# A change to a kernel

A Trainium2 kernel in raw Bass. Each change is traced through the code before it is run; then its result is given, and at the end why.

## The inputs

From the reference program:

~~~python
kernel_name = 'mk_macaron_d2_jaxref_r8_38a9f0'
~~~

The reference program's inputs, by name, type and shape:

~~~text
L0_attn_x: float32 [4, 512, 128]
L0_attn_w_attn: float32 [256, 128]
L0_attn_b_attn: float32 [256]
L0_attn_w_k2: float32 [128, 128]
L0_attn_b_k2: float32 [128]
L0_attn_w_proj: float32 [128, 128]
L0_attn_b_proj: float32 [128]
L0_ffn_W1: float32 [512, 128]
L0_ffn_b1: float32 [512]
L0_ffn_W2: float32 [128, 512]
L0_ffn_b2: float32 [128]
L1_attn_W_attn: float32 [128, 384]
L1_attn_b_attn: float32 [384]
L1_attn_W_proj: float32 [128, 128]
L1_attn_b_proj: float32 [128]
L1_ffn_Wr: float32 [128, 8]
L1_ffn_W1: float32 [8, 128, 512]
L1_ffn_W2: float32 [8, 512, 128]
~~~

## The kernel

This version passes the check below. Parts that the changes do not touch are left out, as marked.

~~~python
from contextlib import ExitStack
import numpy as np
import concourse.bass as bass
from concourse import mybir
F32 = mybir.dt.float32
F32R = mybir.dt.float32r
BF16 = mybir.dt.bfloat16
I32 = mybir.dt.int32
ALU = mybir.AluOpType
ACT = mybir.ActivationFunctionType
AX = mybir.AxisListType
P = 128
D = 128
B, T = 4, 512
NT = T // P
H, HD = 16, 8
HL = 4
NS = H // HL
VW = 32
FF = 512
NF = FF // P
E, CAP = 8, B * T // 8
LG = 256
FE = 512
NG = CAP // P
NTOK = B * T
LN_EPS = 1e-5
DEN_EPS = 1e-6
SCALE = 1.0 / np.sqrt(HD)
MA_SCALE = SCALE * 0.02
NPAIR = NT * (NT + 1) // 2
# ... lines 32 to 34 left out
def constants():
    p = np.arange(P)[:, None]
    f = np.arange(P)[None, :]
    parts = {
# ... lines 39 to 47 left out
        "down": np.broadcast_to(np.tile(np.arange(E, 0, -1.0), NT), (P, NT * E)),
        "slot_base": np.broadcast_to(np.tile(CAP * np.arange(E), NT), (P, NT * E)),
# ... lines 50 to 58 left out
var_eps rstd normed xt_mm xt_ready ffn_h ffn_act ffn_out ffn_base ffn_x x_in
qkv_mm proj_evac split_hi split_lo q_kept k_kept q_stacked k_stacked ma_q ma_k1 ma_k2 ma_k ma_hi ma_lo
mq_kept mk_kept mq_stacked mk_stacked ka_t_mm ka_tok v_aug smax_mm smax_red max_red max_t max_t_evac
max_rows st_mm exp_done pv_mm y_evac y_t rcp y_norm v_next err err_pad ma_mm ma_masked kv_mm kv_evac
ym_mm yar_mm yar_evac y_sum proj_mm attn_base attn_x x_kept
# ... lines 64 to 70 stand in the diff
          l1_w, l1_bv, l1_wp, l1_bp, wr, mw1, mw2, consts, out):
    ctx = ExitStack()
    with ctx:
        def sb(name, shape, dt=F32):
            return ctx.enter_context(nc.sbuf_tensor("sb_" + name, shape, dt))
# ... lines 76 to 80 left out
        pair = [psum(f"pair{i}", [P, 2, 512]) for i in range(2)]
        accum = [psum(f"accum{i}", [P, 512]) for i in range(2)]
        turn = [psum(f"turn{i}", [P, 512]) for i in range(2)]
# ... lines 84 to 88 left out
        def const(name):
            a, b = CONST_COLS[name]
            return cst[:, a:b]
        ident = const("ident")
# ... lines 93 to 103 left out
        l1w = sb("l1w", [P, 3 * D])
        l1wp = sb("l1wp", [P, D])
        wr_sb = sb("wr", [P, E])
        cols = sb("cols", [P, NF + 6])
        rows = sb("rows", [P, 4, D])
        x0 = sb("x0", [P, NT, D])
        x1 = sb("x1", [P, NT, D])
        x_base = sb("x_base", [P, NT, D])
        xa = sb("xa", [P, NT, D])
        xb = sb("xb", [P, NT, D])
        xn = [sb(f"xn{i}", [P, NT, D]) for i in range(3)]
        xnT = sb("xnT", [P, T])
        h_act = sb("h_act", [P, NF, T])
# ... lines 117 to 120 left out
        qf = sb("qf", [P, T])
        kf = sb("kf", [P, T])
        tmp = sb("tmp", [P, T])
        yT = sb("yT", [P, T])
        qs = sb("qs", [P, 2, T], F32R)
        ks = sb("ks", [P, 2, T], F32R)
        qaf = sb("qaf", [P, T])
        kaf = sb("kaf", [P, T])
        ka_tok = sb("ka_tok", [P, NT, D])
        with nc.sbuf_tensor("sb_k_pad", [P, H, T], F32R) as k_pad:
# ... lines 131 to 136 left out
        v_aug = sb("v_aug", [P, NT, H, VW])
        e_pad = sb("e_pad", [P, NT, H, VW])
        v_next = sb("v_next", [P, NT, D])
        err = v_next
        work = sb("work", [P, 4, 2, 512])
        y_ar = sb("y_ar", [P, NT, D])
        y_tmp = [sb(f"y_tmp{i}", [P, T]) for i in range(2)]
        kv = sb("kv", [P, NT - 1, D])
        kv1 = v_next[:].rearrange("p t d -> p (t d)")
# ... lines 146 to 148 left out
        rcp = sb("rcp", [P, NT * H])
        r8 = [sb(f"r8_{i}", [P, NT, E]) for i in range(6)]
        r1 = [sb(f"r1_{i}", [P, NT]) for i in range(9)]
        onehot_bf = sb("onehot_bf", [P, NT, E], BF16)
        carry = sb("carry", [P, E])
        spare = sb("spare", [P, NT])
# ... lines 155 to 160 stand in the diff
        yg = spent[:, 2:NT, NG * D:2 * NG * D].rearrange("p n (g d) -> p n g d", d=D)
        def dram(name, shape):
            return nc.dram_tensor(name, shape, F32, kind="Internal").ap()
        q_scr = dram("q_scr", [H, 4, HD, T])
# ... lines 165 to 176 left out
        def stk_rows(buf, hl, n):
            return buf[VW * hl:VW * hl + n].bitcast(F32)
        def bc(ap, n):
            return ap.unsqueeze(1).broadcast_to([P, n, ap.shape[1]])
# ... lines 181 to 187 stand in the diff
        block = ctx.enter_context(nc.Block())
        @block.sync
        def _(sp):
# ... lines 191 to 210 left out
            for hl in range(HL):
                r = VW * hl + 3 * HD
                dst = k_pad[r:r + 1].rearrange("r (s h) t -> r s h t", s=NS)[:, :, hl, :].bitcast(F32)
# ... lines 214 to 261 left out
                sp.dma_start(tile_rows(x_scr, b), xb[:]).then_inc(s["x_kept"], 16)
# ... lines 263 to 273 left out
            def experts(m):
                sp.wait_ge(s["scattered"], 16 * NT * B * (m + 1))
                for e in range(E):
# ... lines 277 to 279 left out
                    src = xe_scr[e * CAP:(e + 1) * CAP].rearrange("(g p) d -> p g d", p=P)
                    sp.dma_start(xg[:, n % 4], src).then_inc(xg_loaded[n % 4], 16)
# ... lines 282 to 284 left out
                answer(m, E - 1)
            def answer(m, e):
                n = E * m + e
                sp.wait_ge(s["ye_evac"], n + 1)
# ... lines 289 to 309 stand in the diff
                sp.wait_ge(s["x_kept"], 32 * B + 16)
                sp.dma_start(xa[:], tile_rows(x_scr, b)).then_inc(s["x_back"], 16)
                hold(sp, s["mixed"], NT * (B + b) + NT)
                sp.dma_start(tile_rows(out, b), xb[:]).then_inc(s["out_done"], 16)
# ... lines 314 to 317 left out
            sp.wait_ge(s["scattered"], 16 * NT * B * 2)
        @block.gpsimd
        def _(pool):
# ... lines 321 to 336 left out
            def rsqrt(r):
                hold(pool, s["moments"], NT * r + NT)
                pool.tensor_scalar(ve[:], mv[:, :, 1], LN_EPS, None, ALU.add).then_inc(s["var_eps"], 1)
                pool.wait_ge(s["var_eps"], r + 1)
                pool.tensor_tensor(rstd[:], ve[:], const("minus_half"), ALU.pow).then_inc(s["rstd"], 1)
            def add_bias(r, x, row, done):
                pool.wait_ge(s["normed"], NT * r + NT)
                pool.tensor_tensor(x[:], x[:], bc(rows[:, row, :], NT), ALU.add).then_inc(done, 1)
            def low(n, full, parts, sem, value):
                pool.wait_ge(sem, value)
                pool.tensor_tensor(parts[:, 1, :], full[:], parts[:, 0, :].bitcast(F32), ALU.subtract).then_inc(n, 1)
            def scatter(r):
                hold(pool, s["rank_j"], r + 1)
                pool.wait_ge(s["pad_zero"], 80)
                for t in range(NT):
                    pool.indirect_dma_start(xe_scr, bass.IndirectOffsetOnAxis(ap=slot[:, t:t + 1], axis=0),
                                            xn[2][:, t, :], None).then_inc(s["scattered"], 16)
            def gather(r, ready):
                for kept in ye_kept:
                    pool.wait_ge(kept, ready)
# ... lines 357 to 368 stand in the diff
                pool.tensor_copy(v_aug[:].rearrange("p t h v -> p (t h) v")[:, :, 0:HD],
                                 xn[1][:].rearrange("p t (h d) -> p (t h) d", d=HD)).then_inc(s["v_aug"], 1)
            def features(b):
# ... lines 372 to 386 stand in the diff
                rsqrt(2 * f)
                add_bias(2 * f, xa, 0, s["ffn_base"])
                if ahead:
# ... lines 390 to 418 stand in the diff
        def _(act):
            def xt(r):
                act.wait_ge(s["xt_mm"], r + 1)
                act.copy(xnT[:], turn[1][:]).then_inc(s["xt_ready"], 1)
            def gelu(f, fb, banks):
                act.wait_ge(s["ffn_h"], NF * f + fb + 1)
                act.activation(h_act[:, fb, :], banks[fb % len(banks)][:], ACT.Gelu,
                               bias=cols[:, fb:fb + 1]).then_inc(s["ffn_act"], 1)
            def router_exp(r):
                act.wait_ge(s["lg_sub"], r + 1)
                act.activation(r8[1][:], r8[0][:], ACT.Exp).then_inc(s["lg_exp"], 1)
            act.wait_ge(s["bias_prep"], 4)
            def front(step, b):
# ... lines 432 to 448 left out
            def features(b):
                act.wait_ge(s["ma_q"], b + 1)
                act.wait_ge(s["q_kept"], 48 * b + 48)
                act.copy(qs[:, 0, :], qaf[:]).then_inc(s["ma_hi"], 1)
                act.wait_ge(s["ma_k"], b + 1)
                act.wait_ge(s["k_kept"], 48 * b + 48)
                act.copy(ks[:, 0, :], kaf[:]).then_inc(s["ma_hi"], 1)
                act.wait_ge(s["ka_t_mm"], b + 1)
                act.copy(ka_tok[:].rearrange("p t d -> p (t d)"), turn[0][:]).then_inc(s["ka_tok"], 1)
# ... lines 458 to 491 left out
            act.wait_ge(s["scattered"], 16 * NT * B)
            def relu_experts(m):
                for e in range(E):
                    n = E * m + e
                    act.wait_ge(s["xg_t"], n + 1)
                    act.copy(y_tmp[n % 2][:, 0:CAP], turn[n % 2][:, 0:CAP]).then_inc(s["xg_evac"], 1)
# ... lines 498 to 525 stand in the diff
            dve.sem_inc(s["x_kept"], 16)
            dve.sem_inc(s["out_done"], 16)
            dve.wait_ge(s["loaded"], 16 * LOADS)
            w2_flat = w2[:].rearrange("p f d -> p (f d)")
            for i, w in enumerate((w1[:], w2_flat)):
                dve.tensor_reduce(wst[:, i:i + 1], w, AX.X, ALU.add, apply_absolute_value=True).then_inc(s["w_abs"], 1)
            dve.wait_ge(s["w_sum"], 1)
            dve.tensor_scalar(wst[:, 2:4], turn[0][:, 0:2], 1.0 / (FF * D), 1e-8, ALU.mult, ALU.max).then_inc(s["w_scale"], 1)
            dve.wait_ge(s["w_scale"], 1)
            dve.tensor_scalar(wst[:, 4:6], wst[:, 2:4], 0.5, None, ALU.mult).then_inc(s["w_half"], 1)
            dve.tensor_scalar(wst[:, 6:8], wst[:, 2:4], -0.5, None, ALU.mult).then_inc(s["w_half"], 1)
# ... lines 537 to 546 left out
            def moments(r, x):
                for t in range(NT):
                    dve.bn_stats(stats[:, t, :], x[:, t, :]).then_inc(s["stats"], 1)
                hold(dve, s["stats"], NT * r + NT)
                for t in range(NT):
                    dve.bn_aggr(mv[:, t, :], stats[:, t, :]).then_inc(s["moments"], 1)
            def normalise(r, x, dst):
                dve.wait_ge(s["rstd"], r + 1)
                for t in range(NT):
                    dve.tensor_scalar(dst[:, t, :], x[:, t, :], mv[:, t, 0:1], rstd[:, t:t + 1],
                                      ALU.subtract, ALU.mult).then_inc(s["normed"], 1)
            def norm(r, x, dst):
                moments(r, x)
                normalise(r, x, dst)
            def flat(a):
                return a[:].rearrange("p t d -> p (t d)")
# ... lines 563 to 568 left out
            def route(r, b):
# ... lines 570 to 612 left out
                dve.tensor_copy(slot_all[:, bass.ds(b * NT, NT)], slot[:]).then_inc(s["rank_i"], 1)
                dve.tensor_scalar(spare[:], spare[:], float(T), None, ALU.add).then_inc(s["rank_b"], 1)
# ... lines 615 to 619 left out
            def front_mid(b):
                f = ffn_of_front(b)
                ffn_x(f, x0, x1)
                moments(2 * f + 1, x1)
# ... lines 624 to 632 stand in the diff
                dve.reciprocal(kaf[:], tmp[:]).then_inc(s["ma_k"], 1)
            def maxima(b, first, last):
                for n in range(first, last):
                    hs, i = n // (NPAIR // 2), 2 * (n % (NPAIR // 2))
# ... lines 637 to 660 left out
            def batch(b, ahead):
# ... lines 662 to 669 left out
                if ahead:
                    dve.wait_ge(s["v_next"], 32 * b + 32)
                    normalise(2 * ffn_of_front(b + 1) + 1, x1, xn[1])
                answers_out(b, 2)
                if ahead:
                    split_hi(b + 1, 0)
                answers_divide(b, 2)
                if ahead:
# ... lines 678 to 683 stand in the diff
                        dve.wait_ge(s["ym_mm"], NT * b + (n - 4) // 2 + 1)
                    dve.tensor_tensor(work[:, n % 4].rearrange("p a (h q) -> p (a h) q", h=HL),
                                      pair[n % 2][:].rearrange("p a (h q) -> p (a h) q", h=HL),
                                      bc(const("key_before"), 2 * HL), ALU.mult).then_inc(s["ma_masked"], 1)
                    if n % 2 == 1 and n // 2 < NT - 1:
                        dve.wait_ge(s["kv_mm"], (NT - 1) * b + n // 2 + 1)
                        dve.tensor_tensor(kv[:, n // 2, :], turn[0][:, 0:D], const("same_head"), ALU.mult).then_inc(s["kv_evac"], 1)
                dve.wait_ge(s["ym_mm"], NT * b + NT)
                dve.wait_ge(s["yar_evac"], b + 1)
                dve.scalar_tensor_tensor(out=yT[:], in0=accum[0][:], scalar=SCALE, in1=y_tmp[0][:],
                                         op0=ALU.mult, op1=ALU.add).then_inc(s["y_sum"], 1)
                if ahead:
                    maxima(b + 1, 0, 1)
                f = ffn_of_tail(b)
                dve.wait_ge(s["proj_mm"], b + 1)
                dve.wait_ge(s["attn_base"], b + 1)
                dve.tensor_tensor(flat(xa), accum[1][:], flat(x_base), ALU.add).then_inc(s["attn_x"], 1)
# ... lines 701 to 707 stand in the diff
                dve.wait_ge(s["x_kept"], 16 * b + 16)
                ffn_x(f, xa, xb)
                moments(2 * f + 1, xb)
                if ahead:
                    maxima(b + 1, 12, 13)
                else:
                    dve.wait_ge(s["scattered"], 16 * NT * b)
# ... lines 715 to 718 left out
                route(b, b)
            front_in(0)
            front_mid(0)
# ... lines 722 to 728 stand in the diff
                batch(b, True)
            batch(B - 1, False)
            def relu_experts(m):
                for e in range(E):
                    n = E * m + e
                    dve.wait_ge(s["h_mm"], n + 1)
                    dve.tensor_scalar(work[:, n % 2, 1, :], pair[n % 2][:, 1, :], 0.0, None, ALU.max).then_inc(s["h_relu_v"], 1)
                    dve.wait_ge(s["ye_mm"], n + 1)
# ... lines 737 to 800 stand in the diff
                return pe.matmul(dst, lhsT, rhs, start=start, stop=stop, skip_group_check=True)
            def tile(a, t):
                return a[:, t * P:(t + 1) * P]
            def turn_tiles(dst, src):
# ... lines 805 to 807 left out
            def xt(r, x):
                pe.wait_ge(s["normed"], NT * r + NT)
                turn_tiles(turn[1], x).then_inc(s["xt_mm"], 1)
# ... lines 811 to 824 left out
            def route(r, ln):
                pe.wait_ge(s["xt_ready"], ln + 1)
                for t in range(NT):
                    last = mm(accum[0][:, LG + t * E:LG + (t + 1) * E], tile(xnT, t), wr_sb[:])
                last.then_inc(s["lg_mm"], 1)
                pe.wait_ge(s["top_onehot"], r + 1)
                for t in range(NT):
                    dst = accum[0][:, t * E:(t + 1) * E]
                    mm(dst, before_bf[:], onehot_bf[:, t, :], stop=t == 0)
                    for before in range(t):
                        mm(dst, ones_bf[:], onehot_bf[:, before, :], start=False, stop=before == t - 1)
                for t in range(NT):
                    last = mm(accum[0][:, NT * E:NT * E + E], ones_bf[:], onehot_bf[:, t, :], start=t == 0, stop=t == NT - 1)
                last.then_inc(s["rank_mm"], 1)
                pe.wait_ge(s["rank_c"], 2 * r + 2)
# ... lines 840 to 843 left out
            def front(step, b):
# ... lines 845 to 851 left out
                elif step == 7:
                    pe.wait_ge(s["xt_ready"], 2 * f + 2)
                    mm(accum[1][:], tile(wqk, 0), xnT[:]).then_inc(s["qkv_mm"], 1)
                elif step == 8:
                    mm(turn[1][:], tile(wqk, 1), xnT[:]).then_inc(s["qkv_mm"], 1)
# ... lines 857 to 863 stand in the diff
                last.then_inc(s["ka_t_mm"], 1)
            pairs = [(qt, kt) for qt in range(NT) for kt in range(qt + 1)]
            def max_scores(b, first, last_n):
# ... lines 867 to 869 left out
                for n in range(first, last_n):
                    hs, i = n // (NPAIR // 2), 2 * (n % (NPAIR // 2))
                    if n >= 2:
                        pe.wait_ge(s["smax_red"], NS * NPAIR // 2 * b + n - 1)
                    for a in range(2):
                        qt, kt = pairs[i + a]
                        dst = pair[n % 2][:, a, :]
# ... lines 877 to 886 left out
            def batch(b, ahead):
                def scores(n):
                    hs, kt = n // NT, n % NT
                    w = T - P * kt
                    for pr in range(2):
                        u = 2 * n + pr
                        if u >= 2:
                            pe.wait_ge(s["exp_done"], 2 * NS * NT * b + u - 1)
                        for a in range(2):
                            dst = pair[u % 2][:, a, :]
                            mm(dst[:, 0:w], tile(k_pad[:, HL * hs + 2 * pr + a, :], kt), q_stk[:, hs, kt * P:T], stop=False)
                            last = mm(dst[:, 0:P], ident_bf[:], add_k_bf[:], start=False)
                        last.then_inc(s["st_mm"], 1)
                def answers(n):
                    hs, kt = n // NT, n % NT
                    w = T - P * kt
                    pe.wait_ge(s["exp_done"], 2 * NS * NT * b + 2 * n + 2)
                    if kt == 0 and hs >= 1:
                        pe.wait_ge(s["y_evac"], NS * b + hs)
                    for hl in range(HL):
                        last = mm(accum[0][VW * hl:VW * hl + VW, kt * P:T], v_aug[:, kt, HL * hs + hl, :],
                                  work[:, 2 * (n % 2) + hl // 2, hl % 2, 0:w], start=kt == 0, stop=kt == NT - 1)
                    last.then_inc(s["pv_mm"], 1)
# ... lines 910 to 928 left out
                def ma_scores(t):
                    for pr in range(2):
# ... lines 931 to 933 left out
                        for a in range(2):
                            hs = 2 * pr + a
# ... lines 936 to 938 left out
                def ma_answers(t):
                    dst = tile(accum[0], t)
# ... lines 941 to 944 left out
                    for hl in range(HL):
                        for hs in range(NS):
                            last = mm(accum[0][VW * hs:VW * hs + VW, t * P:(t + 1) * P], e_pad[:, t, HL * hs + hl, :],
                                      tile(work[:, (2 * t + hs // 2) % 4, hs % 2, :], hl),
                                      start=t == 0 and hl == 0, stop=hl == HL - 1)
                    last.then_inc(s["ym_mm"], 1)
                pe.wait_ge(s["mq_stacked"], 64 * b + 64)
# ... lines 952 to 959 stand in the diff
                        if t:
                            pe.wait_ge(s["kv_evac"], (NT - 1) * b + t)
                        mm(turn[0][:, 0:D], ka_tok[:, t, :], err[:, t, :], start=t == 0, stop=True).then_inc(s["kv_mm"], 1)
# ... lines 963 to 966 left out
                turn_tiles(turn[1], y_ar).then_inc(s["yar_mm"], 1)
# ... lines 968 to 970 left out
                for t in range(NT):
                    last = mm(tile(accum[1], t), tile(yT, t), wp[:])
# ... lines 973 to 979 stand in the diff
                    pe.wait_ge(s["ka_tok"], b + 2)
                for i in range(NF + 1):
                    ffn_step(f, i, TAIL_BANKS)
                    if ahead:
                        max_scores(b + 1, 4 + 2 * i, 6 + 2 * i)
                xt(2 * f + 1, xn[2])
                if ahead:
                    max_scores(b + 1, 14, NS * NPAIR // 2)
                    max_turn(b + 1)
# ... lines 989 to 995 stand in the diff
            max_turn(0)
            with pe.Fori(0, B - 1) as b:
                batch(b, True)
            batch(B - 1, False)
            def experts(m):
# ... lines 1001 to 1027 left out
                for e in range(E):
                    if e + 1 < E:
                        up(e + 1)
# ... lines 1031 to 1054 stand in the diff
                            pe.wait_ge(s["l1_masked"], 2 * NT * b + n - 1)
                        for a in range(2):
                            hs = 2 * pr + a
# ... lines 1058 to 1064 stand in the diff
                        pe.wait_ge(s["l1_yev"], NT * b + t)
                    for hs in range(NS):
                        if t:
                            mm(tile(accum[0], hs), tile(kv1, hs), tile(qaf, t), stop=False)
                        for hl in range(HL):
# ... lines 1070 to 1096 stand in the diff
    import concourse.bacc as _bacc
    from concourse import mybir as _mybir
# ... lines 1099 to 1123 left out
~~~

## The check

Each version is built for the chip and then run in the instruction-level simulator with its race detector on. The run must end, and the outputs must be finite and agree with the reference within bounds. A version can fail by a data race, a semaphore race, a deadlock, NaN or inf, wrong values, a read of memory that it has not written, or a refusal by the build. The simulator fills memory that was never written with NaN and refuses most reads of bytes that still belong to an earlier tile.

## Change 1, to the kernel above

~~~diff
--- before.py
+++ after.py
@@ -64,7 +64,7 @@
 lg_mm lg_max lg_sub lg_exp top_eq top_cand top_max top_onehot top_sum top_p rank_mm rank_a rank_b rank_c
 rank_d rank_e rank_f rank_g rank_h rank_i rank_j scattered
 xg0 xg1 xg2 xg3 xg_t xg_evac h_mm h_relu_a h_relu_v ye_mm ye_evac ye_kept0 ye_kept1
-gate_in idx_in gathered x_back mixed l1_mm l1_relu l1_min l1_exp l1_feat l1_hi l1_lo l1_v
+gate_in idx_in gathered x_back mixed l1_mm l1_z l1_min l1_exp l1_feat l1_hi l1_lo l1_v l1_vaug l1_qaf
 l1_kt l1_ktok l1_qkept l1_kkept l1_qstk l1_kstk l1_s l1_masked l1_kv l1_kvev l1_y l1_yev l1_yt l1_den l1_rcp l1_yn
 l1_y1t l1_y1ev l1_out l1_base l1_x out_done consts_bf bias_prep""".split()
 def build(nc, x_in, bias_cols, w_attn_t, w_k2_t, w_proj_t, b_proj, w1_t, w2_t, b2,
@@ -155,6 +155,8 @@
         slot = sb("slot", [P, NT], I32)
         slot_all = sb("slot_all", [P, NTOK // P], I32)
         gate_all = sb("gate_all", [P, NTOK // P])
+        slot_in = sb("slot_in", [P, NT], I32)
+        q_feat, v_new = h_act[:, 0, :], h_act[:, 1, :]
         spent = e_pad[:].rearrange("p t h v -> p t (h v)")
         xg = spent[:, :, 0:NG * D].rearrange("p n (g d) -> p n g d", d=D)
         ye = spent[:, 0:2, NG * D:2 * NG * D].rearrange("p n (g d) -> p n g d", d=D)
@@ -181,7 +183,11 @@
         def ffn_of_front(b):
             return 0 if isinstance(b, int) and b == 0 else 2 * b - 1
         def ffn_of_tail(b):
-            return 2 * B - 1 if isinstance(b, int) else 2 * b + 2
+            return 2 * B - 1 if isinstance(b, int) and b == B - 1 else 2 * b + 2
+        def norm_of_entry(b):
+            return 4 * B + ffn_of_front(b)
+        def norm_of_exit(b):
+            return 4 * B + ffn_of_tail(b)
         def hold(eng, sem, value):
             eng.wait_ge(sem, value)
             eng.sem_inc(s["held"], 1)
@@ -289,21 +295,32 @@
                 dst = ye_scr[e * CAP:(e + 1) * CAP].rearrange("(g p) d -> p g d", p=P)
                 sp.dma_start(dst, ye[:, n % 2]).then_inc(ye_kept[n % 2], 16)
             experts(0)
-            with sp.Fori(0, B) as b:
-                sp.wait_ge(s["x_kept"], 16 * B + 16)
+            def x_in_again(b):
                 sp.dma_start(xa[:], tile_rows(x_scr, b)).then_inc(s["x_back"], 16)
-                sp.wait_ge(s["l1_lo"], 2 * b + 1)
+            def stack_l1(b):
+                hold(sp, s["l1_lo"], 2 * b + 1)
                 stack(qs, mq_scr, s["l1_qkept"], (0, 1, 0))
-                sp.wait_ge(s["l1_lo"], 2 * b + 2)
+                hold(sp, s["l1_lo"], 2 * b + 2)
                 stack(ks, mk_scr, s["l1_kkept"], (0, 0, 1))
-                sp.wait_ge(s["l1_qkept"], 48 * b + 48)
+                hold(sp, s["l1_qkept"], 48 * b + 48)
+                if not (isinstance(b, int) and b == 0):
+                    hold(sp, s["l1_s"], 2 * NT * b)
                 for hl in range(HL):
                     sp.dma_start(pad_rows(qa_pad, hl, 24), heads(mq_scr, hl)).then_inc(s["l1_qstk"], 16)
-                sp.wait_ge(s["l1_kkept"], 48 * b + 48)
+                hold(sp, s["l1_kkept"], 48 * b + 48)
                 for hl in range(HL):
                     sp.dma_start(stk_rows(ka_stk, hl, 24), heads(mk_scr, hl)).then_inc(s["l1_kstk"], 16)
+            def x_out_again(b):
                 hold(sp, s["l1_x"], b + 1)
                 sp.dma_start(tile_rows(x_scr, b), xb[:]).then_inc(s["x_kept"], 16)
+            sp.wait_ge(s["x_kept"], 16 * B + 16)
+            x_in_again(0)
+            stack_l1(0)
+            with sp.Fori(0, B - 1) as b:
+                x_in_again(b + 1)
+                stack_l1(b + 1)
+                x_out_again(b)
+            x_out_again(B - 1)
             experts(1)
             with sp.Fori(0, B) as b:
                 sp.wait_ge(s["mixed"], NT * (B + b))
@@ -357,12 +374,14 @@
                 hold(pool, s["idx_in"], r + 1)
                 for t in range(NT):
                     pool.indirect_dma_start(yg[:, t // 2, t % 2, :], None, ye_scr,
-                                            bass.IndirectOffsetOnAxis(ap=slot[:, t:t + 1], axis=0)).then_inc(s["gathered"], 16)
-            def front(b):
+                                            bass.IndirectOffsetOnAxis(ap=slot_in[:, t:t + 1], axis=0)).then_inc(s["gathered"], 16)
+            def front_first(b):
                 f = ffn_of_front(b)
                 rsqrt(2 * f)
                 add_bias(2 * f, x0, 0, s["ffn_base"])
-                rsqrt(2 * f + 1)
+            def front_second(b):
+                rsqrt(2 * ffn_of_front(b) + 1)
+            def front_third(b):
                 low(s["split_lo"], qf, qs, s["split_hi"], 2 * b + 1)
                 low(s["split_lo"], kf, ks, s["split_hi"], 2 * b + 2)
             def values(b):
@@ -372,15 +391,16 @@
                 low(s["split_lo"], qaf, qs, s["ma_hi"], 2 * b + 1)
                 low(s["split_lo"], kaf, ks, s["ma_hi"], 2 * b + 2)
                 pool.tensor_tensor(x_base[:], x1[:], bc(rows[:, 1, :], NT), ALU.add).then_inc(s["attn_base"], 1)
+            def errors(b, hs):
+                pool.wait_ge(s["y_norm"], NS * b + hs + 1)
+                if hs == 0:
+                    pool.wait_ge(s["v_next"], 32 * b + 32)
+                value, answer = (a[:].rearrange("p t (s h d) -> p s t h d", s=NS, h=HL)[:, hs] for a in (v_next, y_ar))
+                blocks = e_pad[:].rearrange("p t (s h) v -> p s t (h v)", s=NS)[:, hs]
+                dst = bass.AP(e_pad, blocks.offset, [blocks.ap[0], blocks.ap[1], [VW + HD, HL], [1, HD]])
+                pool.tensor_tensor(dst, value, answer, ALU.subtract).then_inc(s["err_pad"], 1)
+                pool.tensor_tensor(value, value, answer, ALU.subtract).then_inc(s["err"], 1)
             def tail(b, ahead):
-                hold(pool, s["y_norm"], NS * b + NS)
-                pool.wait_ge(s["v_next"], 32 * b + 32)
-                pool.tensor_tensor(err[:], v_next[:], y_ar[:], ALU.subtract).then_inc(s["err"], 1)
-                hold(pool, s["err"], b + 1)
-                for hl in range(HL):
-                    dst = e_pad[:].rearrange("p t (s h) v -> p h (t s) v", s=NS)[:, hl, :, HD * hl:HD * hl + HD]
-                    src = err[:].rearrange("p t (s h d) -> p h (t s) d", s=NS, h=HL)[:, hl]
-                    pool.tensor_copy(dst, src).then_inc(s["err_pad"], 1)
                 if ahead:
                     values(b + 1)
                 f = ffn_of_tail(b)
@@ -390,29 +410,50 @@
                     features(b + 1)
                 rsqrt(2 * f + 1)
                 scatter(b)
-            front(0)
+            front_first(0)
+            front_second(0)
+            front_third(0)
             pool.wait_ge(s["zeroed"], 9)
             values(0)
             features(0)
             with pool.Fori(0, B - 1) as b:
-                front(b + 1)
+                front_first(b + 1)
+                errors(b, 0)
+                errors(b, 1)
+                front_second(b + 1)
+                errors(b, 2)
+                front_third(b + 1)
+                errors(b, 3)
                 tail(b, True)
+            for hs in range(NS):
+                errors(B - 1, hs)
             tail(B - 1, False)
             pool.wait_ge(s["rank_b"], 2 * B)
             pool.memset(carry[:], 0.0).then_inc(s["zeroed"], 1)
             pool.tensor_copy(spare[:], const("spare_slot")).then_inc(s["zeroed"], 1)
-            with pool.Fori(0, B) as b:
+            def enter(b):
                 gather(b, 8 * E)
-                rsqrt(4 * B + 2 * b)
-                add_bias(4 * B + 2 * b, xb, 3, s["l1_base"])
-                pool.wait_ge(s["l1_exp"], 2 * b + 1)
-                pool.tensor_tensor(qaf[:], qf[:], tmp[:], ALU.add).then_inc(s["l1_feat"], 1)
-                pool.wait_ge(s["l1_exp"], 2 * b + 2)
-                pool.tensor_tensor(kaf[:], kf[:], y_tmp[0][:], ALU.add).then_inc(s["l1_feat"], 1)
-                low(s["l1_lo"], qaf, qs, s["l1_hi"], 2 * b + 1)
+                rsqrt(norm_of_entry(b))
+                low(s["l1_lo"], q_feat, qs, s["l1_hi"], 2 * b + 1)
                 low(s["l1_lo"], kaf, ks, s["l1_hi"], 2 * b + 2)
-                rsqrt(4 * B + 2 * b + 1)
+            def switch_values(b):
+                hold(pool, s["l1_v"], b + 1)
+                pool.tensor_copy(v_aug[:].rearrange("p t h v -> p (t h) v")[:, :, 0:HD],
+                                 v_new.rearrange("p (t h d) -> p (t h) d", t=NT, h=H)).then_inc(s["l1_vaug"], 1)
+            def switch_base(b):
+                pool.tensor_tensor(x_base[:], x1[:], bc(rows[:, 3, :], NT), ALU.add).then_inc(s["l1_base"], 1)
+            enter(0)
+            switch_values(0)
+            switch_base(0)
+            with pool.Fori(0, B - 1) as b:
+                enter(b + 1)
+                hold(pool, s["l1_y"], NT * b + NT)
+                switch_values(b + 1)
+                rsqrt(norm_of_exit(b))
+                switch_base(b + 1)
                 scatter(B + b)
+            rsqrt(norm_of_exit(B - 1))
+            scatter(2 * B - 1)
             with pool.Fori(0, B) as b:
                 gather(B + b, 16 * E)
         @block.scalar
@@ -498,28 +539,42 @@
                     act.wait_ge(s["h_mm"], n + 1)
                     act.activation(work[:, n % 2, 0, :], pair[n % 2][:, 0, :], ACT.Relu).then_inc(s["h_relu_a"], 1)
             relu_experts(0)
-            with act.Fori(0, B) as b:
-                xt(4 * B + 2 * b)
-                bq, bk = cols[:, NF + 3:NF + 4], cols[:, NF + 4:NF + 5]
-                act.wait_ge(s["l1_mm"], 3 * b + 1)
-                act.activation(qf[:], pair[0][:, 0, :], ACT.Relu, bias=bq).then_inc(s["l1_relu"], 1)
-                act.wait_ge(s["l1_mm"], 3 * b + 2)
-                act.activation(kf[:], pair[0][:, 1, :], ACT.Relu, bias=bk).then_inc(s["l1_relu"], 1)
-                act.wait_ge(s["l1_min"], 2 * b + 1)
-                act.activation(tmp[:], tmp[:], ACT.Exp).then_inc(s["l1_exp"], 1)
-                act.wait_ge(s["l1_min"], 2 * b + 2)
-                act.activation(y_tmp[0][:], y_tmp[0][:], ACT.Exp).then_inc(s["l1_exp"], 1)
-                act.wait_ge(s["l1_feat"], 2 * b + 1)
-                act.copy(qs[:, 0, :], qaf[:]).then_inc(s["l1_hi"], 1)
-                act.wait_ge(s["l1_feat"], 2 * b + 2)
-                act.copy(ks[:, 0, :], kaf[:]).then_inc(s["l1_hi"], 1)
+            def enter(step, b):
+                if step == 0:
+                    xt(norm_of_entry(b))
+                elif step <= 2:
+                    i = step - 1
+                    act.wait_ge(s["l1_mm"], 3 * b + i + 1)
+                    act.activation((qf, kf)[i][:], turn[1][:], ACT.Identity,
+                                   bias=cols[:, NF + 3 + i:NF + 4 + i]).then_inc(s["l1_z"], 1)
+                    act.wait_ge(s["l1_min"], 2 * b + i + 1)
+                    least = (tmp, y_tmp[0])[i]
+                    act.activation(least[:], least[:], ACT.Exp).then_inc(s["l1_exp"], 1)
+                else:
+                    act.wait_ge(s["l1_feat"], 2 * b + 1)
+                    act.copy(qs[:, 0, :], q_feat).then_inc(s["l1_hi"], 1)
+                    act.wait_ge(s["l1_feat"], 2 * b + 2)
+                    act.copy(ks[:, 0, :], kaf[:]).then_inc(s["l1_hi"], 1)
+            def switch(b):
+                act.copy(qaf[:], q_feat).then_inc(s["l1_qaf"], 1)
                 act.wait_ge(s["l1_kt"], b + 1)
-                act.copy(ka_tok[:].rearrange("p t d -> p (t d)"), turn[1][:]).then_inc(s["l1_ktok"], 1)
+                act.copy(ka_tok[:].rearrange("p t d -> p (t d)"), turn[0][:]).then_inc(s["l1_ktok"], 1)
+            def leave(b, ahead):
                 act.wait_ge(s["l1_y1t"], b + 1)
                 act.copy(yT[:], turn[1][:]).then_inc(s["l1_y1ev"], 1)
-                xt(4 * B + 2 * b + 1)
+                if ahead:
+                    switch(b + 1)
+                xt(norm_of_exit(b))
                 router_exp(B + b)
-                act.wait_ge(s["scattered"], 16 * NT * (B + b) + 16 * NT)
+            for step in range(4):
+                enter(step, 0)
+            switch(0)
+            with act.Fori(0, B - 1) as b:
+                for step in range(4):
+                    enter(step, b + 1)
+                leave(b, True)
+            leave(B - 1, False)
+            act.wait_ge(s["scattered"], 16 * NT * 2 * B)
             relu_experts(1)
         @block.vector
         def _(dve):
@@ -624,9 +679,10 @@
             def split_hi(b, i):
                 dve.wait_ge(s["proj_evac"], 3 * b + i + 1)
                 dve.tensor_copy((qs, ks)[i][:, 0, :], (qf, kf)[i][:]).then_inc(s["split_hi"], 1)
-            def features(b):
+            def query_features(b):
                 dve.scalar_tensor_tensor(out=qaf[:], in0=qf[:], scalar=0.02, in1=qf[:],
                                          op0=ALU.mult, op1=ALU.min).then_inc(s["ma_q"], 1)
+            def key_features(b):
                 dve.wait_ge(s["proj_evac"], 3 * b + 3)
                 dve.tensor_scalar(tmp[:], tmp[:], 1.0, None, ALU.add).then_inc(s["ma_k1"], 1)
                 dve.wait_ge(s["ma_k1"], b + 1)
@@ -678,6 +734,8 @@
                     split_hi(b + 1, 1)
                 answers_out(b, 3)
                 answers_divide(b, 3)
+                if ahead:
+                    key_features(b + 1)
                 for n in range(2 * NT):
                     dve.wait_ge(s["ma_mm"], 2 * NT * b + n + 1)
                     if n >= 4:
@@ -701,7 +759,7 @@
                 dve.wait_ge(s["attn_x"], b + 1)
                 moments(2 * f, xa)
                 if ahead:
-                    features(b + 1)
+                    query_features(b + 1)
                 normalise(2 * f, xa, xn[0])
                 if ahead:
                     maxima(b + 1, 1, 12)
@@ -722,7 +780,8 @@
             normalise(1, x1, xn[1])
             split_hi(0, 0)
             split_hi(0, 1)
-            features(0)
+            key_features(0)
+            query_features(0)
             maxima(0, 0, NS * NPAIR // 2)
             max_of_tiles(0)
             with dve.Fori(0, B - 1) as b:
@@ -737,64 +796,103 @@
                     if n >= 2:
                         dve.wait_ge(ye_kept[n % 2], 16 * (n // 2))
                     dve.tensor_copy(ye[:, n % 2].rearrange("p g d -> p (g d)"), accum[n % 2][:, 0:NG * D]).then_inc(s["ye_evac"], 1)
-            def combine(r, b, scattered):
-                dve.wait_ge(s["scattered"], 16 * NT * scattered)
-                dve.tensor_copy(slot[:], slot_all[:, bass.ds(b * NT, NT)]).then_inc(s["idx_in"], 1)
+            def combine(r, b, dst):
+                dve.tensor_copy(slot_in[:], slot_all[:, bass.ds(b * NT, NT)]).then_inc(s["idx_in"], 1)
                 dve.tensor_copy(r1[8][:], gate_all[:, bass.ds(b * NT, NT)]).then_inc(s["gate_in"], 1)
                 dve.wait_ge(s["gate_in"], r + 1)
                 dve.wait_ge(s["x_back"], 16 * r + 16)
                 dve.wait_ge(s["gathered"], 16 * NT * r + 16 * NT)
                 for t in range(NT):
-                    dve.scalar_tensor_tensor(out=xb[:, t, :], in0=yg[:, t // 2, t % 2, :], scalar=r1[8][:, t:t + 1],
+                    dve.scalar_tensor_tensor(out=dst[:, t, :], in0=yg[:, t // 2, t % 2, :], scalar=r1[8][:, t:t + 1],
                                              in1=xa[:, t, :], op0=ALU.mult, op1=ALU.add).then_inc(s["mixed"], 1)
                 dve.wait_ge(s["mixed"], NT * r + NT)
             relu_experts(0)
             dve.wait_ge(s["zeroed"], 11)
-            with dve.Fori(0, B) as b:
-                combine(b, b, b + B)
-                norm(4 * B + 2 * b, xb, xn[1])
-                for i, z in enumerate((tmp, y_tmp[0])):
-                    dve.wait_ge(s["l1_relu"], 2 * b + i + 1)
-                    dve.tensor_scalar(z[:], pair[0][:, i, :], cols[:, NF + 3 + i:NF + 4 + i], 0.0,
-                                      ALU.add, ALU.min).then_inc(s["l1_min"], 1)
+            def enter_in(b):
+                if not (isinstance(b, int) and b == 0):
+                    dve.wait_ge(s["l1_base"], b)
+                combine(b, b, x1)
+                norm(norm_of_entry(b), x1, xn[1])
+            def least(b, i):
+                dve.wait_ge(s["l1_z"], 2 * b + i + 1)
+                dve.tensor_scalar((tmp, y_tmp[0])[i][:], (qf, kf)[i][:], 0.0, None, ALU.min).then_inc(s["l1_min"], 1)
+            def feature(b, i):
+                dve.wait_ge(s["l1_exp"], 2 * b + i + 1)
+                dve.scalar_tensor_tensor(out=(q_feat, kaf[:])[i], in0=(qf, kf)[i][:], scalar=0.0, in1=(tmp, y_tmp[0])[i][:],
+                                         op0=ALU.max, op1=ALU.add).then_inc(s["l1_feat"], 1)
+            def values(b):
                 dve.wait_ge(s["l1_mm"], 3 * b + 3)
-                dve.tensor_tensor(v_aug[:, :, :, 0:HD],
-                                  pair[1][:, 0, :].rearrange("p (t h d) -> p t h d", t=NT, h=H),
-                                  rows[:, 2, :].rearrange("p (h d) -> p h d", h=H).unsqueeze(1).broadcast_to([P, NT, H, HD]),
-                                  ALU.add).then_inc(s["l1_v"], 1)
-                for t in range(NT):
-                    for pr in range(2):
-                        n = 2 * t + pr
-                        dve.wait_ge(s["l1_s"], 2 * NT * b + n + 1)
-                        if n >= 4:
-                            dve.wait_ge(s["l1_y"], NT * b + (n - 4) // 2 + 1)
-                        dve.tensor_tensor(work[:, n % 4].rearrange("p a (h q) -> p (a h) q", h=HL),
-                                          pair[n % 2][:].rearrange("p a (h q) -> p (a h) q", h=HL),
-                                          bc(const("key_upto"), 2 * HL), ALU.mult).then_inc(s["l1_masked"], 1)
+                dve.tensor_tensor(v_new.rearrange("p (t d) -> p t d", t=NT), turn[1][:].rearrange("p (t d) -> p t d", t=NT),
+                                  bc(rows[:, 2, :], NT), ALU.add).then_inc(s["l1_v"], 1)
+            def mask(b, t):
+                for pr in range(2):
+                    n = 2 * t + pr
+                    dve.wait_ge(s["l1_s"], 2 * NT * b + n + 1)
+                    if n >= 4:
+                        dve.wait_ge(s["l1_y"], NT * b + (n - 4) // 2 + 1)
+                    dve.tensor_tensor(work[:, n % 4].rearrange("p a (h q) -> p (a h) q", h=HL),
+                                      pair[n % 2][:].rearrange("p a (h q) -> p (a h) q", h=HL),
+                                      bc(const("key_upto"), 2 * HL), ALU.mult).then_inc(s["l1_masked"], 1)
+            def state(b, t):
+                dve.wait_ge(s["l1_kv"], (NT - 1) * b + t + 1)
+                if t:
                     dve.wait_ge(s["l1_y"], NT * b + t + 1)
-                    dve.tensor_copy(y_tmp[1][:], accum[0][:]).then_inc(s["l1_yev"], 1)
-                    if t < NT - 1:
-                        dve.wait_ge(s["l1_kv"], (NT - 1) * b + t + 1)
-                        dve.tensor_tensor(kv1, accum[1][:], const("same_head_v"), ALU.mult).then_inc(s["l1_kvev"], 1)
-                    dve.wait_ge(s["l1_yt"], NT * b + t + 1)
-                    y = turn[0][:].rearrange("p (h v) -> p h v", v=VW)
-                    dve.tensor_scalar(rcp[:, 0:H], y[:, :, HD], DEN_EPS, None, ALU.add).then_inc(s["l1_den"], 1)
-                    dve.wait_ge(s["l1_den"], NT * b + t + 1)
-                    dve.reciprocal(rcp[:, H:2 * H], rcp[:, 0:H]).then_inc(s["l1_rcp"], 1)
-                    dve.wait_ge(s["l1_rcp"], NT * b + t + 1)
-                    dve.tensor_tensor(y_ar[:, t, :].rearrange("p (h d) -> p h d", d=HD), y[:, :, 0:HD],
-                                      rcp[:, H:2 * H].unsqueeze(2).broadcast_to([P, H, HD]), ALU.mult).then_inc(s["l1_yn"], 1)
+                dve.tensor_tensor(kv1, accum[1][:], const("same_head_v"), ALU.mult).then_inc(s["l1_kvev"], 1)
+            def numerators(b, t):
+                dve.wait_ge(s["l1_y"], NT * b + t + 1)
+                if t:
+                    dve.wait_ge(s["l1_yt"], NT * b + t)
+                dve.tensor_copy(y_tmp[1][:], accum[0][:]).then_inc(s["l1_yev"], 1)
+            def divide(b, t):
+                dve.wait_ge(s["l1_yt"], NT * b + t + 1)
+                y = turn[0][:].rearrange("p (h v) -> p h v", v=VW)
+                dve.tensor_scalar(rcp[:, 0:H], y[:, :, HD], DEN_EPS, None, ALU.add).then_inc(s["l1_den"], 1)
+                dve.wait_ge(s["l1_den"], NT * b + t + 1)
+                dve.reciprocal(rcp[:, H:2 * H], rcp[:, 0:H]).then_inc(s["l1_rcp"], 1)
+                dve.wait_ge(s["l1_rcp"], NT * b + t + 1)
+                dve.tensor_tensor(y_ar[:, t, :].rearrange("p (h d) -> p h d", d=HD), y[:, :, 0:HD],
+                                  rcp[:, H:2 * H].unsqueeze(2).broadcast_to([P, H, HD]), ALU.mult).then_inc(s["l1_yn"], 1)
+            def attend(b, ahead):
+                mask(b, 0)
+                state(b, 0)
+                for t in range(NT):
+                    if t + 1 < NT:
+                        mask(b, t + 1)
+                    numerators(b, t)
+                    if ahead and t == 3:
+                        feature(b + 1, 0)
+                        least(b + 1, 1)
+                    if t + 1 < NT - 1:
+                        state(b, t + 1)
+                    divide(b, t)
+                    if ahead and t == 1:
+                        enter_in(b + 1)
+                    if ahead and t == 2:
+                        least(b + 1, 0)
+                if ahead:
+                    feature(b + 1, 1)
+                    values(b + 1)
                 dve.wait_ge(s["l1_out"], b + 1)
                 dve.wait_ge(s["l1_base"], b + 1)
                 dve.wait_ge(s["x_kept"], 16 * (B + b) + 16)
-                dve.tensor_tensor(flat(xb), accum[1][:], flat(xb), ALU.add).then_inc(s["l1_x"], 1)
+                dve.tensor_tensor(flat(xb), accum[1][:], flat(x_base), ALU.add).then_inc(s["l1_x"], 1)
                 dve.wait_ge(s["l1_x"], b + 1)
-                norm(4 * B + 2 * b + 1, xb, xn[2])
+                moments(norm_of_exit(b), xb)
+                hold(dve, s["scattered"], 16 * NT * (B + b))
+                normalise(norm_of_exit(b), xb, xn[2])
                 route(B + b, b)
+            enter_in(0)
+            for i in range(2):
+                least(0, i)
+                feature(0, i)
+            values(0)
+            with dve.Fori(0, B - 1) as b:
+                attend(b, True)
+            attend(B - 1, False)
             relu_experts(1)
             with dve.Fori(0, B) as b:
                 dve.wait_ge(s["out_done"], 16 * b + 16)
-                combine(B + b, b, 2 * B)
+                combine(B + b, b, xb)
         @block.tensor
         def _(pe):
             def mm(dst, lhsT, rhs, start=True, stop=True):
@@ -857,7 +955,7 @@
                 elif step == 9:
                     pe.wait_ge(s["proj_evac"], 3 * b + 1)
                     mm(accum[1][:], wk2[:], xnT[:]).then_inc(s["qkv_mm"], 1)
-            def key_features(b):
+            def turn_keys(b):
                 pe.wait_ge(s["ma_k"], b + 1)
                 for t in range(NT):
                     last = pe.transpose(tile(turn[0], t), tile(kaf, t), ident)
@@ -952,8 +1050,8 @@
                 pe.wait_ge(s["mk_stacked"], 64 * b + 64)
                 pe.wait_ge(s["ka_tok"], b + 1)
                 ma_scores(0)
-                pe.wait_ge(s["err"], b + 1)
-                pe.wait_ge(s["err_pad"], HL * b + HL)
+                pe.wait_ge(s["err"], NS * b + NS)
+                pe.wait_ge(s["err_pad"], NS * b + NS)
                 pe.wait_ge(s["y_norm"], NS * b + NS)
                 for t in range(NT):
                     if t < NT - 1:
@@ -973,7 +1071,7 @@
                 last.then_inc(s["proj_mm"], 1)
                 f = ffn_of_tail(b)
                 if ahead:
-                    key_features(b + 1)
+                    turn_keys(b + 1)
                 xt(2 * f, xn[0])
                 if ahead:
                     max_scores(b + 1, 2, 4)
@@ -989,7 +1087,7 @@
                 route(b, 2 * f + 1)
             for step in range(FRONT_STEPS):
                 front(step, 0)
-            key_features(0)
+            turn_keys(0)
             pe.wait_ge(s["pad_one"], 64)
             max_scores(0, 0, NS * NPAIR // 2)
             pe.wait_ge(s["ka_tok"], 1)
@@ -1031,24 +1129,27 @@
                     down(e)
             pe.wait_ge(s["experts_loaded"], 16 * 2 * E)
             experts(0)
-            with pe.Fori(0, B) as b:
-                xt(4 * B + 2 * b, xn[1])
-                pe.wait_ge(s["xt_ready"], 4 * B + 2 * b + 1)
-                mm(pair[0][:, 0, :], tile(l1w, 0), xnT[:]).then_inc(s["l1_mm"], 1)
-                mm(pair[0][:, 1, :], tile(l1w, 1), xnT[:]).then_inc(s["l1_mm"], 1)
-                for t in range(NT):
-                    last = mm(tile(pair[1][:, 0, :], t), tile(xnT, t), tile(l1w, 2))
-                last.then_inc(s["l1_mm"], 1)
+            def enter(step, b):
+                if step == 0:
+                    xt(norm_of_entry(b), xn[1])
+                elif step <= 2:
+                    if step == 1:
+                        pe.wait_ge(s["xt_ready"], norm_of_entry(b) + 1)
+                    else:
+                        pe.wait_ge(s["l1_z"], 2 * b + 1)
+                    mm(turn[1][:], tile(l1w, step - 1), xnT[:]).then_inc(s["l1_mm"], 1)
+                else:
+                    pe.wait_ge(s["l1_z"], 2 * b + 2)
+                    for t in range(NT):
+                        last = mm(tile(turn[1], t), tile(xnT, t), tile(l1w, 2))
+                    last.then_inc(s["l1_mm"], 1)
+            def turn_key_features(b):
                 pe.wait_ge(s["l1_feat"], 2 * b + 2)
                 for t in range(NT):
-                    last = pe.transpose(tile(turn[1], t), tile(kaf, t), ident)
+                    last = pe.transpose(tile(turn[0], t), tile(kaf, t), ident)
                 last.then_inc(s["l1_kt"], 1)
-                pe.wait_ge(s["l1_qstk"], 64 * b + 64)
-                pe.wait_ge(s["l1_kstk"], 64 * b + 64)
-                pe.wait_ge(s["l1_v"], b + 1)
-                pe.wait_ge(s["l1_min"], 2 * b + 2)
-                pe.wait_ge(s["l1_ktok"], b + 1)
-                def l1_scores(t):
+            def attend(b, ahead):
+                def scores(t):
                     for pr in range(2):
                         n = 2 * t + pr
                         if n >= 2:
@@ -1058,7 +1159,12 @@
                             last = mm(pair[n % 2][:, a, :], tile(ka_stk[:, hs, :], t),
                                       qa_pad[:, HL * hs:HL * hs + HL, t * P:(t + 1) * P])
                         last.then_inc(s["l1_s"], 1)
-                def l1_answers(t):
+                def state(t):
+                    if t:
+                        pe.wait_ge(s["l1_kvev"], (NT - 1) * b + t)
+                    mm(accum[1][:], ka_tok[:, t, :], v_aug[:, t].rearrange("p h v -> p (h v)"),
+                       start=t == 0).then_inc(s["l1_kv"], 1)
+                def answers(t):
                     pe.wait_ge(s["l1_masked"], 2 * NT * b + 2 * t + 2)
                     if t:
                         pe.wait_ge(s["l1_kvev"], (NT - 1) * b + t)
@@ -1070,27 +1176,48 @@
                             last = mm(accum[0][VW * hl:VW * hl + VW, hs * P:(hs + 1) * P], v_aug[:, t, HL * hs + hl, :],
                                       tile(work[:, (2 * t + hs // 2) % 4, hs % 2, :], hl), start=t == 0)
                     last.then_inc(s["l1_y"], 1)
-                l1_scores(0)
-                for t in range(NT):
-                    l1_answers(t)
-                    if t < NT - 1:
-                        mm(accum[1][:], ka_tok[:, t, :], v_aug[:, t].rearrange("p h v -> p (h v)"),
-                           start=t == 0).then_inc(s["l1_kv"], 1)
-                        l1_scores(t + 1)
+                pe.wait_ge(s["l1_qstk"], 64 * b + 64)
+                pe.wait_ge(s["l1_kstk"], 64 * b + 64)
+                pe.wait_ge(s["l1_vaug"], b + 1)
+                pe.wait_ge(s["l1_qaf"], b + 1)
+                pe.wait_ge(s["l1_ktok"], b + 1)
+                scores(0)
+                state(0)
+                for t in range(NT):
+                    if t + 1 < NT:
+                        scores(t + 1)
+                    answers(t)
+                    if t + 1 < NT - 1:
+                        state(t + 1)
                     pe.wait_ge(s["l1_yev"], NT * b + t + 1)
                     if t:
                         pe.wait_ge(s["l1_yn"], NT * b + t)
                     for hs in range(NS):
                         last = pe.transpose(tile(turn[0], hs), tile(y_tmp[1], hs), ident)
                     last.then_inc(s["l1_yt"], 1)
+                    if ahead and t == 2:
+                        enter(0, b + 1)
+                        enter(1, b + 1)
+                if ahead:
+                    enter(2, b + 1)
+                    enter(3, b + 1)
+                    pe.wait_ge(s["l1_v"], b + 2)
                 pe.wait_ge(s["l1_yn"], NT * b + NT)
                 turn_tiles(turn[1], y_ar).then_inc(s["l1_y1t"], 1)
                 pe.wait_ge(s["l1_y1ev"], b + 1)
                 for t in range(NT):
                     last = mm(tile(accum[1], t), tile(yT, t), l1wp[:])
                 last.then_inc(s["l1_out"], 1)
-                xt(4 * B + 2 * b + 1, xn[2])
-                route(B + b, 4 * B + 2 * b + 1)
+                if ahead:
+                    turn_key_features(b + 1)
+                xt(norm_of_exit(b), xn[2])
+                route(B + b, norm_of_exit(b))
+            for step in range(4):
+                enter(step, 0)
+            turn_key_features(0)
+            with pe.Fori(0, B - 1) as b:
+                attend(b, True)
+            attend(B - 1, False)
             experts(1)
 def kernel(**inputs):
     import numpy as _np
~~~

### Trace

1. Hunks in order.
- Semaphores: `l1_relu` goes; `l1_z`, `l1_vaug`, `l1_qaf` come. New `slot_in`; `q_feat`, `v_new` are `h_act[:, 0]` and `h_act[:, 1]`. `norm_of_entry`, `norm_of_exit` index the norms.
- SP: layer 1 becomes a prologue, `Fori(0, B - 1)` and an epilogue over `xa`, `qs`, `ks`, `qa_pad`, `ka_stk`, `x_scr`.
- Pool: `gather` reads `slot_in`; `front` splits in three; `errors` writes `e_pad` and `v_next` per `hs`; layer 1 is pipelined (`v_aug`, `x_base`).
- ACT: layer 1 evacuates `turn[1]` to `qf`, `kf`; `switch` writes `qaf`, `ka_tok`.
- DVE: `key_features(b + 1)` moves ahead of the mask loop; `combine` loses its `scattered` wait and takes `dst`; layer 1 is pipelined.
- PE: `err` and `err_pad` counts become `NS * b + NS`; layer 1 projections use `turn[1]`, key transposes `turn[0]`.

2. `errors` shapes. `value` is [P, 4, 4, 8]; `dst` has counts P, 4, 4, 8. The step `VW + HD` = 40 puts head hl at column 32·hl + 8·hl, as the old slice did; the last element is 127, inside the 128-wide block. Each semaphore gains 4 per batch, and PE waits for 4b + 4.

3. Does the second op of `errors` overwrite what the first reads? `pool.tensor_tensor(dst, value, answer, ...)` reads `value`, and `pool.tensor_tensor(value, value, answer, ...)` writes it with no wait between. The Trainium skill, "GPSIMD Engine Reference", says a core begins the next instruction once its own share of the previous one is finished, and that the danger is reading partitions another core wrote. Both ops keep to each core's partitions, and the read precedes the write on each core. That orders them on the chip.

4. Layer 0 Pool reorder, cycle check. `errors(b, 0)` and `errors(b, 1)` wait `y_norm` 4b + 1 and 4b + 2 before `front_second`. DVE's `normalise(2 * ffn_of_front(b + 1) + 1, ...)` needs that `rstd` and stands just before `answers_out(b, 2)`. `errors(b, 2)` needs `answers_divide(b, 2)`, which follows `split_hi(b + 1, 0)`; `front_third` needs `split_hi(b + 1, 1)`. No printed wait points backwards. The earlier lines of `batch` are left out.

5. Does `key_features(b + 1)` overwrite `kaf` while batch b still reads it? The readers are ACT's `ks` copy, Pool's `low` and PE's `turn_keys(b)`. PE waits `mk_stacked` and `ka_tok` b + 1 before `ma_scores(0)`, but DVE meets `ma_mm` only after the moved call. The moved call follows `split_hi(b + 1, 1)` and `proj_evac` 3b + 6. ACT's `features(b)` waited on `ka_t_mm`, and those copies precede the next front's evacuations in ACT's loop as far as printed. Pool's `features(b)` precedes `front_second(b + 1)`, whose `rstd` DVE has waited for. Nothing open shows.

6. Norm order in layer 1. Entries are 16, 17, 19, 21; exits 18, 20, 22, 23. On Pool, DVE, ACT and PE the order is entry 0 (16), entry 1 (17), exit 0 (18), entry 2 (19), exit 1 (20), entry 3 (21), exit 2 (22), exit 3 (23). Counts rise by one each.

7. SP reload of `xa`. In the old loop each trip began with `sp.wait_ge(s["x_kept"], 16 * B + 16)` and ended with `hold(sp, s["l1_x"], b + 1)`, so the next load of `xa` followed DVE's `combine(b)`. In the new code `x_in_again(b + 1)` follows `stack_l1(b)`, which held `l1_lo` 2b + 1. That chain runs `low`, `l1_hi`, `l1_feat`, a DVE op after `enter_in(b)`, whose `combine` waited `mixed`. The write of `xa` is behind its readers.

8. Can different increments meet `x_back`? `combine` waits 16r + 16. Load r + 1 is issued only after `combine(r)` passed that wait, by step 7. One DMA is in flight at a time.

9. `x_kept`. After layer 0 it stands at 16 + 64 = 80. `x_out_again(b)` adds 16 after `l1_x` b + 1; DVE waits 16(4 + b) + 16, that is 80, 96, 112, 128, before writing `xb`, so store b − 1 is complete. `x_scr` row b is read by load b and stored much later, behind `l1_x`.

10. `qs` and `ks`. ACT `enter(3, b + 1)` writes `qs[:, 0]` after `l1_feat` 2b + 3. SP's stack DMAs for b read it until `l1_qkept` 48b + 48, which SP held before the `l1_qstk` DMAs; PE waited `l1_qstk` before `scores`, and DVE's `feature(b + 1, 0)` follows `mask(b, 3)`. The same chain holds for `ks` through `l1_kstk`. `qa_pad` and `ka_stk` reloads sit behind `hold(sp, s["l1_s"], 2 * NT * b)`.

11. `turn[1]` in the ahead path. `enter(0, b + 1)` transposes after `normed`; for b ≥ 1 the previous reader, ACT `xt(exit b − 1)`, was awaited in PE's `route`. Steps 1 to 3 wait `xt_ready`, `l1_z` 2b + 3 and 2b + 4. `pe.wait_ge(s["l1_v"], b + 2)` covers DVE's read before `turn_tiles(turn[1], y_ar)`. `l1_y1ev` covers ACT's `yT` copy before `xt(exit)`.

12. `turn[0]`. `turn_key_features(b + 1)` follows `l1_yn` 4b + 4, the last DVE read; `attend` waits `l1_ktok` before its transposes. PE `route` as printed writes only `accum[0]`; ACT's `switch` precedes `xt(exit)`, whose `xt_ready` `route` waits for first.

13. Cycle check at t = 2, 3. PE `enter(0, b + 1)` needs `enter_in(b + 1)`, run after `divide(b, 1)`; it needs Pool `enter(b + 1)`, which follows `scatter(B + b − 1)` and `switch_base(b)`, both earlier. DVE `numerators(b, 2)` and `divide(b, 2)` need only PE work before `enter`. `least(b + 1, 0)` needs `l1_z`, from `enter(1)`, issued before `answers(3)`. `least(b + 1, 1)` needs `enter(2, b + 1)`, which PE issues after t = 3's transposes; these need `l1_yev` 4b + 4 (already given by `numerators(b, 3)`) and `l1_yn` 4b + 3 (given by `divide(b, 2)`). The chain advances.

14. `x_base`. `switch_base(b + 1)` follows `rsqrt(exit b)`, held on `moments`, behind `l1_x` b + 1, so the read is done. `x1` is rewritten only after `l1_base` b. `q_feat` rewrite follows `mask`, behind `l1_qaf`.

15. `v_aug`. `switch_values(b + 1)` holds `l1_y` 4b + 4; `state(2)` precedes `answers(3)`, and the Trainium skill, "TensorE: Matmul & The Clock Gate", says matmuls finish in program order. `v_new` is rewritten after `mask`, behind `l1_vaug`.

16. `accum[1]` and `kv1`. PE `state(t)` waits `l1_kvev`; DVE `state(b, t)` waits `l1_y` 4b + t + 1 before overwriting `kv1`. For t = 0 the earlier `answers(3)` was awaited through `l1_out`. `slot_in` rewrite follows `gathered`; the `slot` write in `route` follows `hold(dve, s["scattered"], ...)`.

17. Weighing. No printed chain shows a cycle, a miscount or an unordered access. The riskiest access is the unwaited overwrite of `value` in `errors`, closed only by per-core order; a detector stricter than the chip could flag it. Next come the `turn[1]` reuses, closed by `l1_z` and `l1_v`. The forecast is a pass.

Verdict before the run: it passes the check (chance of passing: 66 in 100).

### Result

The version passed the check.

## Why change 1 passed

A near version failed with a data race:

~~~text
RaceCondition: Single-core race (core 0)
WRITE(sb_x1) without proper synchronization with prior op READ(sb_x1) which is Pool instruction #142, but this WRITE is only synchronized with Pool instructions through #141.
Prior Instruction I-678 :  PL TensorTensor out=[dt.float32@sb_x_base_set:[[512, 128], [1, 512]]] in=[dt.float32@sb_x1_set:[[512, 128], [1, 512]], dt.float32@sb_rows_set+384:[[512, 128], [0, 4], [1, 128]]] op=AluOpType.add  update:S[s_l1_base]++1
[cut]
~~~

From that version to this one:

~~~diff
--- before.py
+++ after.py
@@ -810,4 +810,6 @@
             dve.wait_ge(s["zeroed"], 11)
             def enter_in(b):
+                if not (isinstance(b, int) and b == 0):
+                    dve.wait_ge(s["l1_base"], b)
                 combine(b, b, x1)
                 norm(norm_of_entry(b), x1, xn[1])
~~~

The weakest place was `x1`. Pool's new `switch_base(b)` reads it into `x_base`, and DVE's `combine(b + 1, b + 1, x1)` overwrites it early, at `t == 1` of `attend(b)`. The rule comes from the code and the message: that overwrite needs a wait that shows the reader's completion, such as one on its own increment.

`dve.wait_ge(s["l1_base"], b)` in `enter_in` supplies it. Batches 1, 2 and 3 wait for 1, 2 and 3, which `switch_base(0)`, `(1)` and `(2)` deliver.

Nothing else covers the read. `dve.wait_ge(s["l1_base"], b + 1)` in `attend` stands after the call to `enter_in(b + 1)`. The `gathered` wait counts DMAs that Pool issues later in its queue, and the detector did not take that as completion of the read. The Trainium skill, "GPSIMD Engine Reference", agrees: a Pool instruction's completion gates whatever waits on its semaphore and does not hold back the next Pool instruction.

The near version lacks that wait. Its message names I-678, which writes `sb_x_base`, reads `sb_x1` and `sb_rows_set+384` (row 3, 3 × 128) and increments `s_l1_base`: this is `switch_base`. The writer is not printed; it is likely `combine`'s `scalar_tensor_tensor`. The write was ordered through Pool #141 and the read is #142, likely `switch_base(0)` directly after `switch_values(0)`. Behaviour on the chip is not run.

The trace in hindsight. One clause of step 16 is too broad. Step 14 decided it with "`x1` is rewritten only after `l1_base` b", the wait whose absence fails the near version. Step 17 ranked the unwaited overwrite of `value` in `errors` as riskiest and left `x1` out. The result settles that doubt for the detector, which accepted the pair; on the chip it is not run. The counts hold on recount: norms 16 to 23, `x_kept` waits 80, 96, 112, 128, last column 127. Step 16 says that PE `state(t)` waits `l1_kvev`, but the code does so only under `if t:`; the `accum[1]` write of `state(0)` went untested. Steps 4, 5 and the `slot` write in step 16 rested partly on left-out lines.

To carry over. When a loop is pipelined so that batch b + 1's producer runs inside batch b, list every reader of the buffer it overwrites and check that a wait that shows each reader complete, such as one on its own semaphore, stands before the moved write. A wait later in the same trip, or on DMAs the reader's queue issues afterwards without a wait or drain behind the read, does not cover it.
